# A change to a kernel

A Trainium2 kernel in raw Bass. Each change is traced through the code before it is run; then its result is given, and at the end why.

## The inputs

From the reference program:

~~~python
kernel_name = 'mk_adaln_ffn_d2_seqx_r8_b57a33'
~~~

The reference program's inputs, by name, type and shape:

~~~text
x: float32 [128, 32, 512]
cond_128: float32 [128, 128]
fside_S_0: float32 [32]
L0_cond_weight: float32 [32, 8, 9]
L0_cond_c_weight: float32 [32, 128]
L0_ffn_W_gate: float32 [512, 8]
L0_ffn_b_gate: float32 [8]
L0_ffn_W_e: float32 [8, 512, 512]
L0_ffn_b_e: float32 [8, 512]
L1_cond_W0: float32 [128, 128]
L1_cond_b0: float32 [128]
L1_cond_W1: float32 [128, 128]
L1_cond_b1: float32 [128]
L1_cond_W2: float32 [128, 8]
L1_cond_b2: float32 [8]
L1_cond_weight: float32 [8, 32, 32, 1]
L1_cond_bias_k: float32 [8, 32]
L1_ffn_qweight: int32 [64, 512]
L1_ffn_scales: float32 [512, 1]
L1_ffn_zeros: float32 [512, 1]
L1_ffn_bias: float32 [512]
~~~

## The kernel

This version passes the check below. Parts that the changes do not touch are left out, as marked.

~~~python
from contextlib import ExitStack
import numpy as np
import concourse.bass as bass
from concourse import mybir
F32 = mybir.dt.float32
BF16 = mybir.dt.bfloat16
F32R = mybir.dt.float32r
I32 = mybir.dt.int32
U32 = mybir.dt.uint32
ALU = mybir.AluOpType
ACT = mybir.ActivationFunctionType
AX = mybir.AxisListType
P = 128
N, C, L = 128, 32, 512
SUB = P // C
NG = N // SUB
TAPS, PAD, CG = 9, 4, 8
PH = L // P
B = 32
MH = P // B
SHIFTS = 3
KW = TAPS + 2 * (PH - 1)
E = 8
REGION = P + N * C
NT = (2 * N * C - E) // P + E
SURE = 2 * N * C // P
U = 4
XR = 4
FR = 8
DR = 8
LK = L + 2
NO_PAIR = 1 << 20
EARLY = 8
AHEAD = 4
PRIMED = 4
BLOCKS = N * C // P
RS = B + 2
RK = 2 * B + 6
def live(i, n):
    return not isinstance(i, int) or 0 <= i < n
def wait(eng, sem, value):
    if not isinstance(value, int) or value > 0:
        eng.wait_ge(sem, value)
def stepped(eng, step, first, lo, hi, last):
    assert (hi - lo) % U == 0 and lo % U == 0
    for i in range(first, lo):
        step(i, i % U)
    with eng.Fori(0, (hi - lo) // U) as k:
        base = k * U + lo
        for j in range(U):
            step(base + j, j)
    for i in range(hi, last):
        step(i, i % U)
def unrolled(step, first, last):
    for i in range(first, last):
        step(i, i % U)
def ring_count(i, j, ring):
    return (i - j % ring) * (16 // ring) + 16
def build_program(nc, x, cond, fside, conv_w, ctx_w, w_gate, b_gate, w_e, b_e,
                  w0, b0, w1, b1, w2, b2, mix_w, mix_b, qweight, scales, zeros, bias, out):
    ctx = ExitStack()
    with ctx:
        def sb(name, shape, dt=F32):
            return ctx.enter_context(nc.sbuf_tensor(name, shape, dt))
        def sem(name):
            return ctx.enter_context(nc.semaphore(name))
        def dram(name, shape):
            return nc.dram_tensor(name, shape, F32, kind="Internal").ap()
# ... lines 69 to 76 left out
        we = sb("we", [P, E, PH, L])
        be_bc = sb("be_bc", [P, E, L])
        rows_r = sb("rows_r", [P, N * C], F32R)
        ctx_bc = rows_r[:, :].bitcast(F32)
        token_rows = rows_r[0:RK, :]
        mix_bd = sb("mix_bd", [P, NG, P])
        wq = sb("wq", [P, 4, L], F32R)
        scale_bc = sb("scale_bc", [P, L])
        zero_bc = sb("zero_bc", [P, L])
        bias_bc = sb("bias_bc", [P, L])
        xt = sb("xt", [P, XR, L])
        ring_a = sb("ring_a", [P, 2, L])
        phases = sb("phases", [P, 2, SUB, P + 2])
# ... lines 90 to 97 left out
        before = sb("before", [P, P], BF16)
# ... lines 99 to 174 left out
        mix_sb = sb("mix_sb", [N, C, C])
        words = sb("words", [P, PH, L], I32)
        wsel = words[0:C, 1:4, :].bitcast(F32).rearrange("o a (b q i) -> o (a b) q i", q=PH, i=C)
        wfull = words[0:C, 0, 0:C * KW].bitcast(F32).rearrange("o (i k) -> o i k", k=KW)
        nib_shift = sb("nib_shift", [P, 1], I32)
        block_i = orow_list[:, 1, 0:BLOCKS * E].rearrange("p (j e) -> p j e", e=E)
        least_n = phases[:, 0, :, :].rearrange("p s l -> p (s l)")[:, 0:BLOCKS * E].rearrange("p (j e) -> p j e", e=E)
        pairs_first = words[:, :, :].bitcast(F32).rearrange("p (a k) n -> p a k n", k=2)
        y_t = we[:, 0, :, :]
        found = we[:, 2:6, :, :].rearrange("p e q n -> p (e q) n").rearrange("p (g k) n -> p g k n", k=2)
# ... lines 185 to 197 left out
        bank = [ctx.enter_context(nc.psum_tensor(f"bank{i}", [P, 512], F32)) for i in range(4)]
        ps_both = ctx.enter_context(nc.psum_tensor("bank45", [P, 2, 512], F32))
        bank += [ps_both[:, 0, :], ps_both[:, 1, :]]
        bank += [ctx.enter_context(nc.psum_tensor(f"bank{i}", [P, 512], F32)) for i in (6, 7)]
# ... lines 202 to 210 left out
        mixb_one = sem("mixb_one")
        mixb_split = sem("mixb_split")
        wfull_zero = sem("wfull_zero")
        convw_in = sem("convw_in")
        cond_in = sem("cond_in")
        fs_in = sem("fs_in")
        gate_in = sem("gate_in")
        gate_ident = sem("gate_ident")
        partial_ready = sem("partial_ready")
        bg_in = sem("bg_in")
        mlp_in = sem("mlp_in")
        q_in = sem("q_in")
        be_in = sem("be_in")
        we_in = sem("we_in")
        x_in = [sem(f"x_in{i}") for i in range(XR)]
        dve_taps = sem("dve_taps")
        act_taps = sem("act_taps")
        wT_done = sem("wT_done")
        wconv_ready = sem("wconv_ready")
        condT_done = sem("condT_done")
        condT_ready = sem("condT_ready")
        ctx_mm = sem("ctx_mm")
        ctx_ready = sem("ctx_ready")
        ctx_out = sem("ctx_out")
        ctx_in = [sem(f"ctx_in{i}") for i in range(2)]
        deq = sem("deq")
        xT_ready = sem("xT_ready")
        ph_done = sem("ph_done")
        ph_ready = sem("ph_ready")
        conv_done = sem("conv_done")
        hT_ready = sem("hT_ready")
        tok_done = sem("tok_done")
        tok_ready = sem("tok_ready")
        logit_ready = sem("logit_ready")
        top_ready = sem("top_ready")
        topi_ready = sem("topi_ready")
        expert_ready = sem("expert_ready")
        chosen1_ready = sem("chosen1_ready")
        chosen_ready = sem("chosen_ready")
        rank_done = sem("rank_done")
        rank_ready = sem("rank_ready")
        base_ready = sem("base_ready")
        row_ready = sem("row_ready")
        rowi_ready = sem("rowi_ready")
        scatter_go = sem("scatter_go")
        scattered = [sem(f"scattered{i}") for i in range(U)]
        table = sem("table")
        early = sem("early")
        tab_done = sem("tab_done")
# ... lines 260 to 273 left out
        scatter2_go = sem("scatter2_go")
        pairs_in = [sem(f"pairs_in{i}") for i in range(FR)]
        first_in = [sem(f"first_in{i}") for i in range(PRIMED)]
        x3_in = [sem(f"x3_in{i}") for i in range(XR)]
        ya_ready = sem("ya_ready")
        y_ready = sem("y_ready")
        mixed_done = sem("mixed_done")
        terms_done = sem("terms_done")
        high_ready = sem("high_ready")
        thigh_ready = sem("thigh_ready")
        low_ready = sem("low_ready")
        tlow_ready = sem("tlow_ready")
        lin_done = sem("lin_done")
        biased_done = sem("biased_done")
        colsum_done = sem("colsum_done")
        scaled_ready = sem("scaled_ready")
        out_ready = sem("out_ready")
        out_out = [sem(f"out_out{i}") for i in range(2)]
        N_CONSTS = 16
        WARM_START = 8
        N_RANK = 10
        N_NIBBLES = N_RANK + 3 + 2 + 4 * 2
        N_DEQ = N_NIBBLES + 3 + 3 + 3
        CTX_FIRST = 2 * P
        zeros_t = orow_list[:, 0, :]
        lo1, hi1 = U, NG // 2
        mlp_first = NG - 2 * U
        snap = hi1
        counted = snap - 1
        N_EARLY = 19
        lo2, hi2 = 2 * U, NT // U * U - 2 * U
        block = ctx.enter_context(nc.Block())
        def filled_by(g):
            return EARLY + E * (g + 2)
        def y_of(g):
            return htok[:, g, :] if g < PRIMED else y_t[:, g % U, :]
        def pick_taps(copy, phases_of, taps_ready):
            for t in range(SHIFTS):
                for p in phases_of:
                    k0 = PH * t - p + PH - 1
                    ins = copy(wsel[:, t * PH + p, :, :], wfull[:, :, k0:k0 + PH].rearrange("o i q -> o q i"))
                ins.then_inc(taps_ready, 1)
        @block.sync
        def _(sp):
            sp.dma_start(cond_sb[:, :], cond).then_inc(cond_in, 16)
            sp.dma_start(cw_sb[:, :], ctx_w).then_inc(cond_in, 16)
            sp.wait_ge(wfull_zero, 1)
            for s in range(C // CG):
                rows = slice(s * CG, (s + 1) * CG)
                sp.dma_start(wfull[rows, rows, PH - 1:PH - 1 + TAPS], conv_w[rows]).then_inc(convw_in, 16)
            for g in range(XR):
                sp.dma_start(xt[:, g, :], x_g[g]).then_inc(x_in[g], 16)
            sp.wait_ge(ctx_ready, 1)
            sp.dma_start(ctx_d, ctx_sb[:, :]).then_inc(ctx_out, 16)
            sp.wait_ge(ctx_out, 16)
            ctx_row = ctx_d.rearrange("(a n) c -> a (n c)", a=1)
            for i, cols in enumerate((slice(0, CTX_FIRST), slice(CTX_FIRST, N * C))):
                sp.dma_start(ctx_bc[:, cols], ctx_row[:, cols].to_broadcast((P, cols.stop - cols.start))).then_inc(ctx_in[i], 16)
            def load_we(e):
                return sp.dma_start(we[:, bass.ds(e, 1), :, :].rearrange("m a p n -> m (a p n)"),
                                    w_e[bass.ds(e, 1)].rearrange("a (m p) n -> m (a p n)", p=PH)).then_inc(we_in, 16)
            def zero_head(e):
                return sp.dma_start(lists_d[bass.ds(e * REGION, P), :], zeros_t).then_inc(head_out, 16)
            sp.wait_ge(consts, N_CONSTS)
            load_we(0)
            zero_head(0)
            with sp.Fori(0, NG // XR - 1) as k:
                for j in range(XR):
                    sp.wait_ge(xT_ready, k * XR + j + 1)
                    sp.dma_start(xt[:, j, :], x_g[bass.ds(k * XR + XR + j, 1)].rearrange("a p l -> p (a l)")).then_inc(x_in[j], 16)
                load_we(k + 1)
                zero_head(k + 1)
            sp.wait_ge(early, N_EARLY)
            for j, s in enumerate(scattered):
                sp.wait_ge(s, 32 * len(range(j, counted, U)))
            row_reg = sp.alloc_register("row_reg")
            def list_step(s, j):
                a = s + U
                if live(a, NT):
                    ja = j
                    if isinstance(a, int) and a == EARLY:
                        sp.wait_ge(head_out, 16 * E)
                        for i, scat in enumerate(scattered):
                            sp.wait_ge(scat, 32 * len(range(i, NG, U)))
                        sp.wait_ge(tab_ready, 2)
                    if isinstance(a, int) and a < EARLY:
                        sp.reg_load(row_reg, tab_early[0:1, 0, a:a + 1])
                    else:
                        sp.reg_load(row_reg, tab[0:1, bass.ds(a - EARLY, 1)])
                    row = sp.snap(row_reg, min_val=0, max_val=E * REGION - P)
                    if isinstance(a, int) and a < XR:
                        sp.wait_ge(xT_ready, NG - XR + a + 1)
                    else:
                        wait(sp, lT_ready, a - XR + 1)
                        wait(sp, pair_ready, a - XR + 1)
                    for mh in range(MH):
                        sp.dma_start(xt[mh * B:(mh + 1) * B, ja, :].rearrange("r (h n) -> r h n", h=MH),
                                     lists_d[bass.ds(row, P), mh * P:(mh + 1) * P].rearrange("(h r) n -> r h n", r=B)
                                     ).then_inc(list_in[ja], 16)
                    sp.dma_start(keys[:, ja, :], lists_d[bass.ds(row, P), L:LK]).then_inc(list_in[ja], 16)
            for s in range(-U, lo2):
                list_step(s, s % U)
            for g in range(PRIMED):
                sp.dma_start(htok[:, g, :], x_g[g]).then_inc(x3_in[g % XR], 16)
            stepped(sp, list_step, lo2, lo2, hi2 - U, NT - U)
            def load_x(a):
                sp.dma_start(xt[:, a % XR, :], x_g[a]).then_inc(x3_in[a % XR], 16)
            def load_pairs(a):
                sp.dma_start(found[:, a % FR, :, :], pairs_g[a]).then_inc(pairs_in[a % FR], 16)
            sp.wait_ge(lT_ready, NT)
            for g in range(PRIMED, PRIMED + XR):
                load_x(g)
            sp.wait_ge(exp_done, NT)
            for g in range(PRIMED, PRIMED + FR):
                if filled_by(g - 1) < NT:
                    for i, done in enumerate(result_out):
                        sp.wait_ge(done, 16 * len(range(i, min(filled_by(g), NT), U)))
                load_pairs(g)
            def row_step(g, j):
                sp.wait_ge(out_ready, g + 1)
                sp.dma_start(out_g[g], orow[:, j % 2, :]).then_inc(out_out[j % 2], 16)
                a, b = g + PRIMED + XR, g + PRIMED + FR
                if live(a, NG):
                    sp.wait_ge(ya_ready, a - XR + 1)
                    load_x(a)
                if live(b, NG):
                    sp.wait_ge(y_ready, b - FR + 1)
                    load_pairs(b)
# ... lines 402 to 405 left out
        def _(pool):
# ... lines 407 to 435 left out
            for dst, src in ((w0_sb[:, :], w0), (w1_sb[:, :], w1), (w2_sb[:, :], w2),
                             (b0_sb[:, :], b0.rearrange("(n a) -> n a", a=1)),
                             (b1_sb[:, :], b1.rearrange("(n a) -> n a", a=1)),
                             (b2_bc[:, :], b2.rearrange("(a e) -> a e", a=1).to_broadcast((P, E))),
                             (mixw_sb, mix_w.rearrange("k o i a -> k (o i a)")),
                             (mixb_w[:, :], mix_b)):
                pool.dma_start(dst, src).then_inc(mlp_in, 16)
            pool.memset(mix_bd[:, :, :], 0.0).then_inc(mixbd_zero, 1)
            def scatter_step(g, j):
                wait(pool, tok_ready, g + 1)
                wait(pool, key_ready, g + 1)
                wait(pool, rowi_ready, g + 1)
                pool.sem_inc(scatter_go, 1)
                for k in range(2):
                    pool.indirect_dma_start(lists_d, bass.IndirectOffsetOnAxis(ap=row_i[:, j, k:k + 1], axis=0),
                                            token_list[:, j, :], None, bounds_check=E * REGION - 1,
                                            oob_is_err=False).then_inc(scattered[j], 16)
            stepped(pool, scatter_step, 0, lo1, hi1, NG)
            pool.memset(token_rows.bitcast(F32), 1.0).then_inc(mixb_one, 1)
            for s in range(NT):
                pool.wait_ge(result_ready, s + 1)
                pool.wait_ge(pair_ready, s + 1)
                if s == EARLY:
                    for i, done in enumerate(result_out):
                        pool.wait_ge(done, 16 * len(range(i, EARLY, U)))
                pool.sem_inc(scatter2_go, 1)
                pool.indirect_dma_start(pairs_d, bass.IndirectOffsetOnAxis(ap=pair_i[:, s % DR:s % DR + 1], axis=0),
                                        ring_b[:, s % U, :], None, bounds_check=2 * N * C - 1,
                                        oob_is_err=False).then_inc(result_out[s % U], 16)
                for g in range(PRIMED):
                    if s == filled_by(g) + 2:
                        pool.wait_ge(deq, N_DEQ)
                        for i, done in enumerate(result_out):
                            pool.wait_ge(done, 16 * len(range(i, filled_by(g), U)))
                        wait(pool, y_ready, g - 1)
                        pool.dma_start(pairs_first[:, g % 2, :, :], pairs_g[g]).then_inc(first_in[g], 16)
        @block.scalar
        def _(act):
            act.dma_start(fs_bc[:, :], fside.rearrange("(a c) -> a c", a=1).to_broadcast((P, C))).then_inc(fs_in, 16)
            act.wait_ge(ident_ready, 2)
            act.copy(g0[:, 0:1], ident[:, 0:1])
            act.wait_ge(convw_in, 16 * (C // CG))
            pick_taps(act.copy, range(PH // 2, PH), act_taps)
            def step1(g, j):
                a = g + 1
                if live(a, NG):
                    wait(act, ph_done, a + 1)
                    wait(act, conv_done, a - 1)
                    act.copy(phases[:, (j + 1) % 2, :, 1:P + 1].rearrange("k s (h l) -> k h s l", h=MH),
                             ps_ph[:, :].rearrange("k (h s l) -> k h s l", h=MH, s=SUB)).then_inc(ph_ready, 1)
                b = g - 2
                if live(b, NG):
                    jb = (j - 2) % U
                    wait(act, expert_ready, b + 1)
                    act.copy(token_list[:, jb, L:LK],
                             expert_of[:, bass.ds(b, 1), 0:2].rearrange("p a k -> p (a k)")).then_inc(key_ready, 1)
                a = g - 1
                if live(a, NG):
                    ja = (j - 1) % U
                    wait(act, partial_ready, a + 1)
                    wait(act, scattered[ja], (a - ja) * (32 // U))
                    rows = htok[:, ja, :].rearrange("t (h b q l) -> t b q h l", h=MH, b=2, q=2)
                    for b in range(2):
                        ins = act.copy(rows[:, b, :, :, :],
                                       ps_both[:, b, 0:2 * (E + P)].rearrange("t (q n) -> t q n", q=2)[:, :, E:].rearrange("t q (h l) -> t q h l", h=MH))
                    ins.then_inc(tok_ready, 1)
                if isinstance(g, int) and g == -1:
                    act.dma_start(bg_bc[:, :], b_gate.rearrange("(a e) -> a e", a=1).to_broadcast((P, E))).then_inc(bg_in, 16)
                    act.dma_start(scale_bc[:, :], scales.rearrange("n a -> a n").to_broadcast((P, L))).then_inc(q_in, 16)
                    act.dma_start(zero_bc[:, :], zeros.rearrange("n a -> a n").to_broadcast((P, L))).then_inc(q_in, 16)
                    act.dma_start(bias_bc[:, :], bias.rearrange("(a n) -> a n", a=1).to_broadcast((P, L))).then_inc(q_in, 16)
                if isinstance(g, int) and g == lo1 - 1:
                    for r in range(8):
                        act.dma_start(words[r:P:8, :, :], qweight.rearrange("(q w) n -> w q n", q=PH)).then_inc(q_in, 16)
                    act.dma_start(be_bc[:, :, :].rearrange("p e n -> p (e n)"),
                                  b_e.rearrange("(a e) n -> a (e n)", a=1).to_broadcast((P, E * L))).then_inc(be_in, 16)
                if isinstance(g, int) and g >= mlp_first:
                    if g == mlp_first:
                        act.wait_ge(mlp_in, 16 * 8)
                        act.wait_ge(mlp_mm, 1)
                        act.activation(g0[:, :], ps_misc[:, 0:N], ACT.Gelu, bias=b0_sb[:, 0:1]).then_inc(mlp_ev, 1)
                    if g == mlp_first + 1:
                        act.wait_ge(mlp_mm, 2)
                        act.activation(g1[:, :], ps_misc[:, 0:N], ACT.Gelu, bias=b1_sb[:, 0:1]).then_inc(mlp_ev, 1)
                    if g == mlp_first + 3:
                        act.wait_ge(mlp_ev, 5)
                        act.activation(att_x[:, :], att[:, :], ACT.Exp, accum_out=att_s[:, 0:1]).then_inc(mlp_ev, 1)
            act.wait_ge(pads_ready, 2)
            stepped(act, step1, -1, lo1, hi1, NG + 2)
            act.wait_ge(mlp_mm, 7)
            def step2(s, j):
                a = s
                if live(a, NT):
                    wait(act, sum_ready, a + 1)
                    wait(act, result_out[j], (a - j) * (16 // U))
                    act.activation(ring_b[:, j, :], ring_a[:, j % 2, :], ACT.Relu, scale=0.5).then_inc(result_ready, 1)
            def store_mix():
                act.wait_ge(mlp_ev, 11)
                act.wait_ge(mixb_split, 3)
                act.dma_start(mixb_d[0], mixb_hi[:, :].bitcast(F32)).then_inc(mix_out, 16)
                act.dma_start(mixb_d[1], mixb_lo[:, :].bitcast(F32)).then_inc(mix_out, 16)
                act.dma_start(mix_d, mix_sb[:, :, :]).then_inc(mix_out, 16)
            def load_mix():
                act.wait_ge(mixbd_zero, 1)
                act.wait_ge(mix_out, 48)
                act.wait_ge(mixb_one, 1)
                for half in range(2):
                    pair = 2 * B + 2 * half
                    act.dma_start(token_rows[pair:pair + 2, :].bitcast(F32),
                                  mixb_d[half:half + 1].rearrange("a n c -> a (n c)").to_broadcast((2, N * C))).then_inc(mix_in, 16)
                for s in range(SUB):
                    rows = slice(s * C, (s + 1) * C)
                    act.dma_start(mix_bd[rows, :, rows],
                                  mix_d.rearrange("(g s) i o -> s i g o", s=SUB)[s]).then_inc(mix_in, 16)
            for s in range(lo2):
                step2(s, s % U)
                if s == 6:
                    store_mix()
            for s in range(lo2, 12):
                step2(s, s % U)
                if s == 8:
                    load_mix()
            def step3(g, j):
                if live(g, NG):
                    wait(act, terms_done, g + 1)
                    act.copy(token_rows[0:RS, g * P:(g + 1) * P], ps_terms[j % 2][0:RS, 0:P]).then_inc(thigh_ready, 1)
                a = g + 1
                if live(a, NG):
                    ja = (j + 1) % 2
                    wait(act, mixed_done, a + 1)
                    wait(act, lin_done, a - 1)
                    act.copy(high[:, ja, :], ps_mix[ja][:, :]).then_inc(high_ready, 1)
            stepped(act, step2, 12, 12, hi2, hi2)
            for s in range(hi2, NT):
                step2(s, s % U)
                if s == 60:
                    step3(-1, U - 1)
                if s == 63:
                    step3(0, 0)
            unrolled(step3, 1, NG)
        @block.vector
        def _(dve):
            def transpose_x(a, ja):
                wait(dve, x_in[ja], ring_count(a, ja, XR))
                wait(dve, ph_done, a - 1)
                dve.transpose(ring_a[:, ja % 2, :].rearrange("m (h q i) -> m q h i", h=MH, q=PH),
                              xt[:, ja, :].rearrange("c (h l q) -> c q h l", h=MH, q=PH)).then_inc(xT_ready, 1)
            dve.memset(wfull[:, :, :], 0.0).then_inc(wfull_zero, 1)
            dve.wait_ge(condT_done, 2)
# ... lines 585 to 596 left out
            def deq_step(ins):
                deqs[0] += 1
                ins.then_inc(deq, 1)
                dve.wait_ge(deq, deqs[0])
            def odd_even():
                deq_step(dve.tensor_scalar(odd_i[:, :], lane_i[:, :], 1, None, ALU.bitwise_and))
                deq_step(dve.tensor_copy(odd[:, :], odd_i[:, :]))
                deq_step(dve.tensor_scalar(even[:, :], odd[:, :], -1.0, 1.0, ALU.mult, ALU.add))
            def nibble_shifts():
                dve.wait_ge(q_in, 16 * (8 + 3))
                deq_step(dve.tensor_scalar(nib_shift[:, :], lane_i[:, :], 7, None, ALU.bitwise_and))
                deq_step(dve.tensor_scalar(nib_shift[:, :], nib_shift[:, :], 2, None, ALU.logical_shift_left))
            def nibbles(first):
                nibble = orow[:, 1, :].bitcast(I32)
                for q in (first, first + 1):
                    deq_step(dve.tensor_scalar(nibble, words[:, q, :], nib_shift[:, 0:1], 15, ALU.logical_shift_right, ALU.bitwise_and))
                    deq_step(dve.tensor_copy(wq[:, q, :], nibble))
            def rank_masks():
                deq_step(dve.tensor_scalar(ones_r[:, :], zero_row[:, :], 1.0, None, ALU.add))
                deq_step(dve.tensor_scalar(cls_i[:, :], lane_i[:, :], 1, None, ALU.logical_shift_right))
                deq_step(dve.tensor_copy(cls_p[:, :], cls_i[:, :]))
                deq_step(dve.tensor_scalar(term[:, 3:4], cls_p[:, :], 0.0, -1.0, ALU.is_equal, ALU.mult))
                deq_step(dve.tensor_scalar(term[:, 0:1], cls_p[:, :], float(B // 2), -1.0, ALU.is_equal, ALU.mult))
                deq_step(dve.tensor_tensor(term[:, 0:1], term[:, 0:1], term[:, 3:4], ALU.add))
                deq_step(dve.tensor_scalar(term[:, 1:2], cls_p[:, :], float(B), None, ALU.is_equal))
                deq_step(dve.tensor_scalar(term[:, 3:4], cls_p[:, :], float(B + 1), None, ALU.is_equal))
                deq_step(dve.tensor_tensor(term[:, 1:2], term[:, 1:2], term[:, 3:4], ALU.add))
                deq_step(dve.tensor_scalar(term[:, 2:3], cls_p[:, :], float(B + 2), None, ALU.is_equal))
            full = words[0:RK, 0, :].bitcast(F32)
            full_high = orow[0:RK, 1, :]
            full_low = orow[0:RK, 0, :]
            def rank_sums():
                dve.wait_ge(colsum_done, 1)
                deq_step(dve.tensor_tensor(full, ps_low[0][0:RK, :], scale_bc[0:RK, :], ALU.mult))
                deq_step(dve.scalar_tensor_tensor(full, zero_bc[0:RK, :], float(-L), full, ALU.mult, ALU.add))
                deq_step(dve.tensor_scalar(full, full, term[0:RK, 1:2], None, ALU.mult))
            def rank_rows():
                deq_step(dve.scalar_tensor_tensor(full, zero_bc[0:RK, :], term[0:RK, 0:1], full, ALU.mult, ALU.add))
                deq_step(dve.scalar_tensor_tensor(full, bias_bc[0:RK, :], term[0:RK, 2:3], full, ALU.mult, ALU.add))
                deq_step(dve.tensor_copy(full_high.bitcast(F32R), full))
            def rank_split():
                deq_step(dve.tensor_tensor(full_low, full, full_high, ALU.subtract))
                deq_step(dve.tensor_scalar(full, full_high, even[0:RK, 0:1], None, ALU.mult))
                deq_step(dve.scalar_tensor_tensor(terms_w[:, :], full_low, odd[0:RK, 0:1], full, ALU.mult, ALU.add))
            transpose_x(1, 1)
            dve.wait_ge(consts, N_CONSTS)
            dve.wait_ge(bg_in, 16)
            def mix_softmax(step):
                if step == 3:
                    dve.wait_ge(mlp_mm, 3)
                    dve.tensor_tensor(att_n[:, :], ps_misc[:, 0:E], b2_bc[:, :], ALU.add).then_inc(mlp_ev, 1)
                    dve.wait_ge(mlp_ev, 3)
                    dve.tensor_reduce(att_m[:, :], att_n[:, :], AX.X, ALU.max).then_inc(mlp_ev, 1)
                    dve.wait_ge(mlp_ev, 4)
                    dve.tensor_scalar(att[:, :], att_n[:, :], att_m[:, 0:1], None, ALU.subtract).then_inc(mlp_ev, 1)
                if step == 4:
                    dve.wait_ge(mlp_ev, 6)
                    dve.reciprocal(att_r[:, :], att_s[:, :]).then_inc(mlp_ev, 1)
                    dve.wait_ge(mlp_ev, 7)
                    dve.tensor_scalar(att_n[:, :], att_x[:, :], att_r[:, 0:1], None, ALU.mult).then_inc(mlp_ev, 1)
                if step == 5:
                    dve.wait_ge(mlp_mm, 4)
                    dve.tensor_copy(attT[:, :], ps_misc[0:E, 0:N]).then_inc(mlp_ev, 1)
            def step1(g, j):
                a, b = g - 1, g - 2
                ja, jb = (j - 1) % U, (j - 2) % U
                if isinstance(g, int) and g in (0, 2):
                    dve.wait_ge(ctx_in[g // 2], 16)
                if isinstance(g, int) and g >= mlp_first:
                    mix_softmax(g - mlp_first)
                if live(g, NG):
                    wait(dve, conv_done, g + 1)
                    wait(dve, tok_done, g - 1)
                    dve.tensor_tensor(hT[:, j % 2, :].rearrange("m (p s o) -> m s p o", p=PH, s=SUB),
                                      ps_conv[j % 2][:, :].rearrange("m (s p o) -> m s p o", s=SUB, p=PH),
                                      ctx_bc[:, bass.ds(g * P, P)].rearrange("m (s a o) -> m s a o", s=SUB, a=1).to_broadcast((P, SUB, PH, C)),
                                      ALU.add).then_inc(hT_ready, 1)
                if live(g + 2, NG):
                    transpose_x(g + 2, (j + 2) % U)
                if live(a, NG):
                    wait(dve, tok_done, a + 1)
                    dve.tensor_reduce(partial[:, :], ps_both[:, :, 0:2 * (E + P)].rearrange("t b (q n) -> t b q n", q=2)[:, :, :, 0:E].rearrange("t b q e -> t e b q"),
                                      AX.XY, ALU.add).then_inc(partial_ready, 1)
                if live(b, NG):
                    wait(dve, rank_done, b + 1)
                    wait(dve, base_ready, b)
                    dve.tensor_tensor(rank[:, :], ps_rank[:, 0:E], base[:, :], ALU.add).then_inc(rank_ready, 1)
                if live(a, NG):
                    wait(dve, partial_ready, a + 1)
                    dve.tensor_tensor(logit[:, :], partial[:, :], bg_bc[:, :], ALU.add).then_inc(logit_ready, 1)
                if live(a, NG):
                    wait(dve, logit_ready, a + 1)
                if live(b, NG):
                    wait(dve, rank_ready, b + 1)
                    dve.tensor_tensor(base[:, :], base[:, :], ps_rank[:, E:2 * E], ALU.add).then_inc(base_ready, 1)
                if live(a, NG):
                    dve.max(top[:, :], logit[:, :]).then_inc(top_ready, 1)
                    wait(dve, top_ready, a + 1)
                if live(b, NG):
                    for k in range(2):
                        dve.scalar_tensor_tensor(picked[:, k, :], iota_e[:, :], expert_of[:, bass.ds(b, 1), 1 + k:2 + k].rearrange("p a k -> p (a k)"),
                                                 rank[:, :], ALU.is_equal, ALU.mult,
                                                 accum_out=row_of[:, bass.ds(b, 1), k:k + 1].rearrange("p a k -> p (a k)")).then_inc(row_ready, 1)
                if live(a, NG):
                    dve.max_index(topi[:, :], top[:, :], logit[:, :]).then_inc(topi_ready, 1)
                if live(b, NG):
                    wait(dve, row_ready, 2 * b + 2)
                    wait(dve, scattered[jb], (b - jb) * (32 // U))
                    dve.tensor_scalar(row_i[:, jb, :], row_of[:, bass.ds(b, 1), :].rearrange("p a k -> p (a k)"), 0.0, None, ALU.add).then_inc(rowi_ready, 1)
                if live(a, NG):
                    wait(dve, topi_ready, a + 1)
                    dve.tensor_scalar(expert_of[:, bass.ds(a, 1), 1:3].rearrange("p a k -> p (a k)"), topi[:, 0:2], 0.0, None, ALU.add).then_inc(expert_ready, 1)
                    wait(dve, expert_ready, a + 1)
                    e1, e2 = (expert_of[:, bass.ds(a, 1), 1 + k:2 + k].rearrange("p a k -> p (a k)") for k in range(2))
                    dve.tensor_scalar(chosen1[:, :], iota_e[:, :], e1, None, ALU.is_equal).then_inc(chosen1_ready, 1)
                    wait(dve, chosen1_ready, a + 1)
                    wait(dve, rank_done, a - 3)
                    dve.scalar_tensor_tensor(chosen[:, ja, :], iota_e[:, :], e2, chosen1[:, :], ALU.is_equal, ALU.add).then_inc(chosen_ready, 1)
            n_early = [0]
            def early_op(*stage):
                for ins in stage:
                    ins.then_inc(early, 1)
                n_early[0] += len(stage)
            def early_wait():
                dve.wait_ge(early, n_early[0])
            def early_table(step):
# ... lines 723 to 747 left out
                if step == 8:
                    early_wait()
                    early_op(dve.tensor_tensor(early_mask[:, :, :], early_start[:, :].rearrange("p (a e) -> p a e", a=1).to_broadcast((P, EARLY, E)),
                                               slot_e[:, :, :], ALU.is_le))
                    early_wait()
                    early_op(dve.tensor_tensor(early_prod[:, :, :], early_mask[:, :, :],
                                               early_step[:, :].rearrange("p (a e) -> p a e", a=1).to_broadcast((P, EARLY, E)), ALU.mult))
                if step == 9:
                    early_wait()
# ... lines 757 to 763 left out
            def step1_late(g, j):
                step1(g, j)
                if snap <= g <= snap + 10:
                    early_table(g - snap)
            def transpose_list(a, ja):
                wait(dve, list_in[ja], (a - ja) * (80 // XR) + 80)
                wait(dve, exp_done, a - AHEAD + 1)
                dve.transpose(lT[:, ja, :].rearrange("m (p h r) -> m h p r", p=PH, h=MH),
                              xt[:, ja, :].rearrange("r (h p l) -> r h p l", h=MH, p=PH)).then_inc(lT_ready, 1)
                wait(dve, result_out[ja], 16 * ((a - DR - ja) // U + 1))
                dve.scalar_tensor_tensor(pair_i[:, a % DR:a % DR + 1], keys[:, ja, 1:2], slot_expert[:, a:a + 1],
                                         keys[:, ja, 0:1], ALU.not_equal, ALU.add).then_inc(pair_ready, 1)
            def add_bias(s, j):
                if isinstance(s, int) and s < EARLY:
                    expert = dve.value_load(tab_early[0:1, 1, s:s + 1], min_val=0, max_val=E - 1)
                else:
                    expert = dve.value_load(tab[1:2, bass.ds(s - EARLY, 1)], min_val=0, max_val=E - 1)
                wait(dve, exp_done, s + 1)
                wait(dve, result_ready, s - 1)
                dve.tensor_tensor(ring_a[:, j % 2, :], ps_exp[j % 2][:, :],
                                  be_bc[:, bass.ds(expert, 1), :].rearrange("p a n -> p (a n)"), ALU.add).then_inc(sum_ready, 1)
            stepped(dve, step1, 0, lo1, hi1, hi1)
            for g in range(hi1, NG - 2):
                step1_late(g, g % U)
            assert n_early[0] == N_EARLY
            early_wait()
            transpose_list(0, 0)
            step1(NG - 2, (NG - 2) % U)
            transpose_list(1, 1)
            step1(NG - 1, (NG - 1) % U)
            dve.wait_ge(tok_done, NG - 1)
            transpose_list(2, 2)
            step1(NG, NG % U)
            dve.wait_ge(tok_done, NG)
            transpose_list(3, 3)
            dve.wait_ge(be_in, 16)
            add_bias(0, 0)
            step1(NG + 1, (NG + 1) % U)
            add_bias(1, 1)
            n = [0]
            def then(*stage):
                for ins in stage:
                    ins.then_inc(table, 1)
                n[0] += len(stage)
                dve.wait_ge(table, n[0])
            dve.wait_ge(base_ready, NG)
            then(dve.scalar_tensor_tensor(tint[:, :], base[:, :], float(P - 1), region[:, :], ALU.add, ALU.subtract))
            then(dve.tensor_scalar(tshift[:, :], tint[:, :], 7, None, ALU.logical_shift_right))
            then(dve.tensor_tensor(late_n[:, :], tshift[:, :], early_taken[:, :], ALU.subtract))
            then(dve.tensor_tensor(least_n, late_n[:, :].rearrange("p (a e) -> p a e", a=1).to_broadcast((P, BLOCKS, E)), block_i, ALU.min),
                 dve.scalar_tensor_tensor(offs[:, :], late_n[:, :], float(-P), base[:, :], ALU.mult, ALU.add))
            then(dve.tensor_reduce(below[:, :], least_n, AX.X, ALU.add))
            then(dve.scalar_tensor_tensor(below_ok[:, :], below[:, :], lane[:, 0:1], one_row[:, :], ALU.is_le, ALU.mult, accum_out=block_at[:, :]),
                 dve.tensor_scalar(used[:, :], below[:, BLOCKS - 1:BLOCKS], lane[:, 0:1], None, ALU.is_gt))
            transpose_list(4, 0)
            add_bias(2, 2)
            then(dve.tensor_scalar(prefix[:, 0, E:], late_n[:, :], block_at[:, 0:1], None, ALU.is_gt),
                 dve.scalar_tensor_tensor(least[:, :], late_n[:, :], block_at[:, 0:1], one_row[:, 0:E], ALU.min, ALU.mult, accum_out=blocks_done[:, :]))
            then(dve.tensor_tensor(prefix[:, 1, E:], prefix[:, 0, E:], prefix[:, 0, E - 1:2 * E - 1], ALU.add),
                 dve.tensor_tensor(turn[:, :], lane[:, :], blocks_done[:, :], ALU.subtract))
# ... lines 824 to 837 left out
            def copy_mix(k):
                dve.wait_ge(mlp_mm, 5 + k)
                src = ps_kernels[k][:, :].rearrange("n (o i) -> n i o", i=C)
                dve.tensor_copy(mix_sb[:, :, k * 16:k * 16 + 16], src).then_inc(mlp_ev, 1)
            def split_mix_bias():
                dve.wait_ge(mlp_mm, 7)
                dve.tensor_copy(mixb_sb[:, :], ps_misc[:, 0:C]).then_inc(mixb_split, 1)
                dve.tensor_copy(mixb_hi[:, :], ps_misc[:, 0:C]).then_inc(mixb_split, 1)
                dve.wait_ge(mixb_split, 2)
                dve.tensor_tensor(mixb_lo[:, :], mixb_sb[:, :], mixb_hi[:, :].bitcast(F32), ALU.subtract).then_inc(mixb_split, 1)
# ... lines 848 to 855 left out
            def step2(s, j):
                if live(s + AHEAD - 2, NT):
                    transpose_list(s + AHEAD - 2, (j + AHEAD - 2) % U)
                if isinstance(s, int) and s in side_work:
                    side_work[s]()
                if live(s, NT):
                    add_bias(s, j)
            def step3(g, j):
# ... lines 864 to 869 left out
                if PRIMED <= a < NG:
                    wait(dve, x3_in[ja], ring_count(a, ja, XR))
                    wait(dve, pairs_in[a % FR], (a - PRIMED) // FR * 16 + 16)
                    wait(dve, out_ready, a - 3)
                    dve.tensor_tensor(y_t[:, ja, :], xt[:, ja, :], found[:, a % FR, 0, :], ALU.add).then_inc(ya_ready, 1)
                if live(c, NG):
                    wait(dve, lin_done, c + 1)
                    scaled = ps_lin[c % U][:, :]
                    dve.tensor_tensor(scaled, scaled, scale_bc[:, :], ALU.mult).then_inc(scaled_ready, 1)
                if PRIMED <= a < NG:
                    wait(dve, ya_ready, a + 1)
# ... lines 881 to 891 left out
            def first_y(g):
                def add_pairs():
                    dve.wait_ge(x3_in[g % XR], 16)
                    dve.wait_ge(first_in[g], 16)
                    dve.tensor_tensor(htok[:, g, :], htok[:, g, :], pairs_first[:, g % 2, 0, :], ALU.add).then_inc(ya_ready, 1)
                    dve.wait_ge(ya_ready, g + 1)
                    dve.scalar_tensor_tensor(htok[:, g, :], htok[:, g, :], 1.0, pairs_first[:, g % 2, 1, :], ALU.mult, ALU.add,
                                             accum_out=ysum[:, g:g + 1]).then_inc(y_ready, 1)
                return add_pairs
            def first_low():
                dve.wait_ge(mix_in, 16 * (2 + SUB))
                step3(-1, U - 1)
# ... lines 904 to 911 left out
        def _(pe):
            def warm_up(times):
                for _ in range(times):
                    pe.transpose(bank[0][:, 0:P], ident[:, :], ident[:, :])
            def transpose_phases(a, ja):
                wait(pe, xT_ready, a + 1)
                wait(pe, ph_ready, a)
                for h in range(MH):
                    mm = pe.transpose(ps_ph[:, h * P:(h + 1) * P], ring_a[:, ja % 2, h * P:(h + 1) * P], ident[:, :])
                mm.then_inc(ph_done, 1)
# ... lines 922 to 955 left out
            def count_ranks(a, ja):
                wait(pe, chosen_ready, a + 1)
                wait(pe, base_ready, a)
                pe.matmul(ps_rank[:, 0:E], before[:, :], chosen[:, ja, :], start=True, stop=True)
                pe.matmul(ps_rank[:, E:2 * E], ones[:, :], chosen[:, ja, :], start=True, stop=True).then_inc(rank_done, 1)
            def gate_and_rows(a, ja):
                wait(pe, hT_ready, a + 1)
                wait(pe, partial_ready, a)
                wait(pe, tok_ready, a)
                if isinstance(a, int) and a == 0:
                    pe.wait_ge(gate_in, 16)
                    pe.wait_ge(gate_ident, PH)
                    pe.wait_ge(consts, N_CONSTS)
                for p in range(PH):
                    cols = slice(p % 2 * (E + P), (p % 2 + 1) * (E + P))
                    mm = pe.matmul(ps_both[:, p // 2, cols], hT[:, ja % 2, p * P:(p + 1) * P], wg[:, p, :], start=True, stop=True)
                mm.then_inc(tok_done, 1)
            def step1(g, j):
                if live(g, NG):
                    wait(pe, ph_ready, g + 1)
                    wait(pe, hT_ready, g - 1)
                    if isinstance(g, int) and g == 0:
                        pe.wait_ge(wconv_ready, SHIFTS)
                    for s in range(SUB):
                        for t in range(SHIFTS):
                            mm = pe.matmul(ps_conv[j % 2][:, s * P:(s + 1) * P], phases[:, j % 2, s, t:t + P],
                                           wconv[:, t, :, :].rearrange("k p o -> k (p o)"),
                                           start=(t == 0), stop=(t == SHIFTS - 1))
                    mm.then_inc(conv_done, 1)
                if live(g + 1, NG):
                    transpose_phases(g + 1, j + 1)
                for_rank = (count_ranks, g - 2, (j - 2) % U)
                for_gate = (gate_and_rows, g - 1, (j - 1) % U)
                last = isinstance(g, int) and g == NG
                for part, a, ja in (for_gate, for_rank) if last else (for_rank, for_gate):
                    if live(a, NG):
                        part(a, ja)
                if isinstance(g, int) and g >= mlp_first:
                    mix_layers(g - mlp_first)
            stepped(pe, step1, 0, lo1, hi1, NG)
            def product(s, j):
                if isinstance(s, int) and s < EARLY:
                    expert = pe.value_load(tab_early[0:1, 1, s:s + 1], min_val=0, max_val=E - 1)
                else:
                    expert = pe.value_load(tab[1:2, bass.ds(s - EARLY, 1)], min_val=0, max_val=E - 1)
                wait(pe, lT_ready, s + 1)
                wait(pe, sum_ready, s - 1)
                for p in range(PH):
                    mm = pe.matmul(ps_exp[j % 2][:, :], lT[:, j, p * P:(p + 1) * P],
                                   we[:, bass.ds(expert, 1), p, :].rearrange("m a n -> m (a n)"),
                                   start=(p == 0), stop=(p == PH - 1))
                mm.then_inc(exp_done, 1)
            def step2(s, j):
                if isinstance(s, int) and s >= SURE:
                    in_use = pe.value_load(tab[2:3, s - EARLY:s - EARLY + 1], min_val=0, max_val=1)
                    with pe.If(in_use > 0):
                        product(s, j)
                    with pe.Else():
                        pe.wait_ge(exp_done, s)
                        pe.wait_ge(lT_ready, s + 1)
                        pe.sem_inc(exp_done, 1)
                else:
                    product(s, j)
                if isinstance(s, int) and s == 15:
                    pe.wait_ge(deq, N_NIBBLES)
                    for q in range(PH):
                        mm = pe.matmul(ps_low[0][0:RK, :], ones_r[:, :], wq[:, q, :], start=(q == 0), stop=(q == 3))
                    mm.then_inc(colsum_done, 1)
# ... lines 1024 to 1034 left out
            pe.transpose(ps_misc[0:3, 256:256 + P], tab_f[:, :], ident[:, :]).then_inc(tab_done, 1)
            pe.matmul(ps_misc[:, 256 + P:256 + 2 * P], tab_f[:, 1:2].to_broadcast((P, P)), ident[:, :], start=True, stop=True).then_inc(tab_done, 1)
            for s in range(5, EARLY):
                product(s, s % U)
            pe.wait_ge(tab_ready, 2)
            def mix_group(a):
                wait(pe, y_ready, a + 1)
                wait(pe, low_ready, a - 1)
                for q in range(4):
                    mm = pe.matmul(ps_mix[a % 2][:, q * P:(q + 1) * P], y_of(a)[:, q * P:(q + 1) * P],
                                   mix_bd[:, a, :], start=True, stop=True)
                mm.then_inc(mixed_done, 1)
            def sum_terms(a):
                wait(pe, tlow_ready, a - 1)
                pe.matmul(ps_terms[a % 2][0:RS, 0:P], ysum[:, a % FR:a % FR + 1].to_broadcast((P, RS)),
                          mix_bd[:, a, :], start=True, stop=True).then_inc(terms_done, 1)
            def step3(g, j):
# ... lines 1052 to 1087 left out
_INS = ['x', 'cond_128', 'fside_S_0', 'L0_cond_weight', 'L0_cond_c_weight', 'L0_ffn_W_gate', 'L0_ffn_b_gate',
# ... lines 1089 to 1091 left out
def kernel(**inputs):
# ... lines 1093 to 1096 left out
    for name in _INS:
        a = np.ascontiguousarray(inputs[name])
        arrays[f"in_{name}"] = a
        args.append(nc.dram_tensor(f"in_{name}", a.shape, mybir.dt.from_np(a.dtype), kind="ExternalInput").ap())
    result = nc.dram_tensor("out", (N, C, L), F32, kind="ExternalOutput").ap()
# ... lines 1102 to 1105 left out
~~~

## The check

Each version is built for the chip and then run in the instruction-level simulator with its race detector on. The run must end, and the outputs must be finite and agree with the reference within bounds. A version can fail by a data race, a semaphore race, a deadlock, NaN or inf, wrong values, a read of memory that it has not written, or a refusal by the build. The simulator fills memory that was never written with NaN and refuses most reads of bytes that still belong to an earlier tile.

## Change 1, to the kernel above

~~~diff
--- before.py
+++ after.py
@@ -232,7 +232,7 @@
         ctx_mm = sem("ctx_mm")
         ctx_ready = sem("ctx_ready")
         ctx_out = sem("ctx_out")
-        ctx_in = [sem(f"ctx_in{i}") for i in range(2)]
+        ctx_in = [sem(f"ctx_in{i}") for i in range(3)]
         deq = sem("deq")
         xT_ready = sem("xT_ready")
         ph_done = sem("ph_done")
@@ -295,6 +295,7 @@
         N_NIBBLES = N_RANK + 3 + 2 + 4 * 2
         N_DEQ = N_NIBBLES + 3 + 3 + 3
         CTX_FIRST = 2 * P
+        CTX_PIECE = U * P
         zeros_t = orow_list[:, 0, :]
         lo1, hi1 = U, NG // 2
         mlp_first = NG - 2 * U
@@ -327,7 +328,7 @@
             sp.dma_start(ctx_d, ctx_sb[:, :]).then_inc(ctx_out, 16)
             sp.wait_ge(ctx_out, 16)
             ctx_row = ctx_d.rearrange("(a n) c -> a (n c)", a=1)
-            for i, cols in enumerate((slice(0, CTX_FIRST), slice(CTX_FIRST, N * C))):
+            for i, cols in enumerate((slice(0, CTX_FIRST), slice(CTX_FIRST, CTX_PIECE))):
                 sp.dma_start(ctx_bc[:, cols], ctx_row[:, cols].to_broadcast((P, cols.stop - cols.start))).then_inc(ctx_in[i], 16)
             def load_we(e):
                 return sp.dma_start(we[:, bass.ds(e, 1), :, :].rearrange("m a p n -> m (a p n)"),
@@ -338,7 +339,11 @@
             load_we(0)
             zero_head(0)
             with sp.Fori(0, NG // XR - 1) as k:
+                cols = bass.ds(k * CTX_PIECE + CTX_PIECE, CTX_PIECE)
                 for j in range(XR):
+                    if j == 2:
+                        sp.wait_ge(xT_ready, k * XR + 3)
+                        sp.dma_start(ctx_bc[:, cols], ctx_row[:, cols].to_broadcast((P, CTX_PIECE))).then_inc(ctx_in[2], 16)
                     sp.wait_ge(xT_ready, k * XR + j + 1)
                     sp.dma_start(xt[:, j, :], x_g[bass.ds(k * XR + XR + j, 1)].rearrange("a p l -> p (a l)")).then_inc(x_in[j], 16)
                 load_we(k + 1)
@@ -501,14 +506,10 @@
                     ins.then_inc(tok_ready, 1)
                 if isinstance(g, int) and g == -1:
                     act.dma_start(bg_bc[:, :], b_gate.rearrange("(a e) -> a e", a=1).to_broadcast((P, E))).then_inc(bg_in, 16)
-                    act.dma_start(scale_bc[:, :], scales.rearrange("n a -> a n").to_broadcast((P, L))).then_inc(q_in, 16)
-                    act.dma_start(zero_bc[:, :], zeros.rearrange("n a -> a n").to_broadcast((P, L))).then_inc(q_in, 16)
-                    act.dma_start(bias_bc[:, :], bias.rearrange("(a n) -> a n", a=1).to_broadcast((P, L))).then_inc(q_in, 16)
-                if isinstance(g, int) and g == lo1 - 1:
-                    for r in range(8):
-                        act.dma_start(words[r:P:8, :, :], qweight.rearrange("(q w) n -> w q n", q=PH)).then_inc(q_in, 16)
-                    act.dma_start(be_bc[:, :, :].rearrange("p e n -> p (e n)"),
-                                  b_e.rearrange("(a e) n -> a (e n)", a=1).to_broadcast((P, E * L))).then_inc(be_in, 16)
+                if isinstance(g, int) and hi1 + 2 <= g < hi1 + 6:
+                    e = slice((g - hi1 - 2) * 2, (g - hi1 - 2) * 2 + 2)
+                    act.dma_start(be_bc[:, e, :].rearrange("p e n -> p (e n)"),
+                                  b_e[e].rearrange("(a e) n -> a (e n)", a=1).to_broadcast((P, 2 * L))).then_inc(be_in, 16)
                 if isinstance(g, int) and g >= mlp_first:
                     if g == mlp_first:
                         act.wait_ge(mlp_in, 16 * 8)
@@ -549,6 +550,13 @@
                                   mix_d.rearrange("(g s) i o -> s i g o", s=SUB)[s]).then_inc(mix_in, 16)
             for s in range(lo2):
                 step2(s, s % U)
+                act.dma_start(words[s:P:8, :, :], qweight.rearrange("(q w) n -> w q n", q=PH)).then_inc(q_in, 16)
+                if s == 1:
+                    act.dma_start(scale_bc[:, :], scales.rearrange("n a -> a n").to_broadcast((P, L))).then_inc(q_in, 16)
+                if s == 3:
+                    act.dma_start(zero_bc[:, :], zeros.rearrange("n a -> a n").to_broadcast((P, L))).then_inc(q_in, 16)
+                if s == 5:
+                    act.dma_start(bias_bc[:, :], bias.rearrange("(a n) -> a n", a=1).to_broadcast((P, L))).then_inc(q_in, 16)
                 if s == 6:
                     store_mix()
             for s in range(lo2, 12):
@@ -662,6 +670,8 @@
                 ja, jb = (j - 1) % U, (j - 2) % U
                 if isinstance(g, int) and g in (0, 2):
                     dve.wait_ge(ctx_in[g // 2], 16)
+                elif j == 0 and live(g, NG):
+                    wait(dve, ctx_in[2], g * (16 // U))
                 if isinstance(g, int) and g >= mlp_first:
                     mix_softmax(g - mlp_first)
                 if live(g, NG):
@@ -796,7 +806,7 @@
             step1(NG, NG % U)
             dve.wait_ge(tok_done, NG)
             transpose_list(3, 3)
-            dve.wait_ge(be_in, 16)
+            dve.wait_ge(be_in, 16 * 4)
             add_bias(0, 0)
             step1(NG + 1, (NG + 1) % U)
             add_bias(1, 1)
~~~

### Trace

1. The diff, hunk by hunk.
 - `ctx_in` grows from 2 to 3 semaphores.
 - `CTX_PIECE = U * P` = 512 is new.
 - SP's second context load shrinks to columns 256..511 of `ctx_bc`.
 - SP's `Fori` gains a broadcast load of 512 columns per trip into `ctx_bc`, counted on `ctx_in[2]`, with an extra wait on `xT_ready`.
 - ACT step1 loses the scale, zero, bias and `words` loads, and `be_bc` becomes four loads of two experts each.
 - ACT's loop `for s in range(lo2)` gains the eight `words` loads and the three broadcasts, all on `q_in`.
 - DVE step1 gains `wait(dve, ctx_in[2], g * (16 // U))`.
 - DVE's `be_in` target becomes 64.

2. Coverage of `ctx_bc`. NG = 32, so `sp.Fori(0, NG // XR - 1)` runs k = 0..6. The piece starts at k*512+512: k=0 writes 512..1023, k=3 writes 2048..2559, k=6 writes 3584..4095. With 0..255 and 256..511 before the loop, all 4096 columns are written once. The last piece ends exactly at N*C, so nothing is out of bounds. Source and destination have equal shapes [128, 512] in F32, since `ctx_bc` is the F32 bitcast of `rows_r`. `load_we` already moves between two `bass.ds` addresses on this queue, so the form is legal.

3. Does DVE wait before each read? `step1(g)` reads columns g*128..g*128+127.
 - g=0 waits `ctx_in[0]` and g=2 waits `ctx_in[1]`, which covers g=0..3.
 - In the `Fori`, j==0 falls at g = 4, 8, 12, asking 16, 32, 48.
 - Unrolled, g = 16, 20, 24, 28 ask 64, 80, 96, 112.
 - Piece k serves g = 4k+4..4k+7, and the count at its first reader is 16(k+1). At g=28 that is 7*16 = 112, which is all seven loads.
 - g=32 has j==0, but `live(g, NG)` is false and it does not read the context.
 
 In the loop, `isinstance(g, int)` is false, so the `elif` is taken as intended. Every read has its piece behind it, provided the count cannot be mixed between loads.

4. Can two loads in flight share `ctx_in[2]`? The Trainium skill's DMA page warns that a count can be filled by early completions of a later DMA. Load k follows `sp.wait_ge(xT_ready, k * XR + 3)`. For k=1 this is 7, the transpose of a=6. Transposes 0 and 1 precede the loop (the visible `transpose_x(1, 1)` and its predecessor), and `transpose_x(g + 2, ...)` then gives a=6 in step1(4). That call comes after the wait for 16 at the head of step1(4). So load 1 is issued only after load 0 has fully landed and been observed. For k=6 the value is 27, a=26, in step1(24), after the wait for 96 = six loads. At most one load is outstanding on this semaphore at each wait. The extra `wait_ge` repeats the value of the ordinary wait for j=2.

5. Does that wait close a cycle? step1(4) needs piece 0, whose load needs `xT_ready` 3, the transpose a=2 made in step1(0). step1(8) needs piece 1, whose load needs `xT_ready` 7 from step1(4). Before that, SP passes j=0 and j=1 of trip 1 at values 5 and 6, from step1(2) and step1(3). Each dependence points backwards. The x load for j=2 sits behind a DMA issue only. No cycle here.

6. The later user of the same bytes: `pool.memset(token_rows.bitcast(F32), 1.0)` covers partitions 0..69 of all columns. Pool first passes `rowi_ready` up to NG, incremented by DVE in step1(33), after the wait for 112 and after the `hT_ready` adds whose results fed the last groups. The final context load and its readers are therefore ordered ahead of the memset.

7. `be_bc`. ACT's unrolled step1 covers g = 16..33. The condition `hi1 + 2 <= g < hi1 + 6` selects 18, 19, 20, 21, with e = 0:2, 2:4, 4:6, 6:8. `b_e[e]` is [2, 512], flattened to [1, 1024] and broadcast; the destination is [128, 1024]. Four increments make 64, and DVE's `dve.wait_ge(be_in, 16 * 4)` precedes `add_bias(0, 0)`, the first printed reader. Waiting for the total leaves no partial count to misread.

8. `words` and the broadcasts. lo2 = 8, so s = 0..7 gives `words[s:P:8]` for all eight residues, and s = 1, 3, 5 give scale, zero and bias. The total is 11*16 = 176, equal to `dve.wait_ge(q_in, 16 * (8 + 3))`. All removed loads reappear with the same sources and destinations.

9. Old contents of `words`: `wfull` and `wsel` alias it, read for the taps. The loads now start after step2(0), far after the convolutions that consumed the taps, so moving them later only adds distance. The next printed users are `nibbles` (behind the `q_in` wait in `nibble_shifts`), then `full` and `pairs_first` after the nibbles. `scale_bc`, `zero_bc` and `bias_bc` are read in `rank_sums`, `rank_rows` and step3, after the same DVE wait.

10. Could DVE block on `q_in` before ACT can issue the last load? ACT issues residue 7 after step2(7), which waits `sum_ready` 8, i.e. `add_bias(7)`. A `nibble_shifts` in DVE's `side_work` at s ≤ 7 would precede that add and hang. The `side_work` table is in left-out lines, so its key is not visible. What is printed: ACT's `store_mix` at s == 6 needs `mlp_ev` 11 and `mixb_split` 3, so the two `copy_mix` calls and `split_mix_bias` take early steps. PE asks `N_NIBBLES` only after product(15), and the nibbles count after ten rank masks and three odd/even steps. These place the nibbles plausibly at s between 8 and 15, but the key itself stays open. No printed line shows a hang.

11. Neighbours on ACT: the new DMA issues follow `step2(s)` and carry no waits. `store_mix` still runs at s == 6, and its semaphores are unaffected. One added semaphore and no added SBUF are small growth.

12. Forecast: the riskiest printed access is the rolling context load on a shared semaphore. It is closed by `sp.wait_ge(xT_ready, k * XR + 3)` together with the DVE wait at j==0. The remaining doubt is the hidden `side_work` key against the delayed `q_in` loads, which would be a hang. The printed lines point to a pass.

Verdict before the run: it passes the check (chance of passing: 82 in 100).

### Result

The version passed the check. It also gave the right result on a Trainium2 chip.

## Why change 1 passed

A near version failed with a semaphore race:

~~~text
SemaphoreRace: DVE (I-2571) waits for semaphore $132 ctx_in1 >= 16, which can be met by SP (I-67) (incremented it to 16) and also by SP (I-89) (incremented it to 32): on hardware the wait may pass after either.
~~~

From that version to this one:

~~~diff
--- before.py
+++ after.py
@@ -233,5 +233,5 @@
         ctx_ready = sem("ctx_ready")
         ctx_out = sem("ctx_out")
-        ctx_in = [sem(f"ctx_in{i}") for i in range(2)]
+        ctx_in = [sem(f"ctx_in{i}") for i in range(3)]
         deq = sem("deq")
         xT_ready = sem("xT_ready")
@@ -341,7 +341,8 @@
             with sp.Fori(0, NG // XR - 1) as k:
                 cols = bass.ds(k * CTX_PIECE + CTX_PIECE, CTX_PIECE)
-                sp.wait_ge(xT_ready, k * XR + 1)
-                sp.dma_start(ctx_bc[:, cols], ctx_row[:, cols].to_broadcast((P, CTX_PIECE))).then_inc(ctx_in[1], 16)
                 for j in range(XR):
+                    if j == 2:
+                        sp.wait_ge(xT_ready, k * XR + 3)
+                        sp.dma_start(ctx_bc[:, cols], ctx_row[:, cols].to_broadcast((P, CTX_PIECE))).then_inc(ctx_in[2], 16)
                     sp.wait_ge(xT_ready, k * XR + j + 1)
                     sp.dma_start(xt[:, j, :], x_g[bass.ds(k * XR + XR + j, 1)].rearrange("a p l -> p (a l)")).then_inc(x_in[j], 16)
@@ -671,5 +672,5 @@
                     dve.wait_ge(ctx_in[g // 2], 16)
                 elif j == 0 and live(g, NG):
-                    wait(dve, ctx_in[1], g * (16 // U) + 16)
+                    wait(dve, ctx_in[2], g * (16 // U))
                 if isinstance(g, int) and g >= mlp_first:
                     mix_softmax(g - mlp_first)
~~~

The easiest place to break is the rolling context load, because several loads count on one semaphore. The near version put them on `ctx_in[1]`, which already counted the pre-loop load, and issued the first after `xT_ready` 1. Transpose 0 gives that value before DVE's wait for `ctx_in[1]` at g=2. The message says a wait for 16 can be met by the increment to 16 or to 32; the pair is likely that g=2 wait, the pre-loop load and trip 0's load.

Here `ctx_in[1]` is incremented once. The loop loads use `ctx_in[2]`, and `sp.wait_ge(xT_ready, k * XR + 3)` spaces them. For k=1 it asks 7, given by the transpose of a=6 in step1(4), after DVE has passed its wait for 16. For k=6 it asks 27, from step1(24), after the wait for 96. So each load starts only once DVE has seen the previous one land, and the g=28 wait asks 112, seven loads.

The deciding rule is the message's: a wait must not be meetable by an increment that it does not count and that is ordered neither after the wait nor after the increments it counts. The Trainium skill's DMA page gives the hardware reason: loads in flight on one semaphore can fill each other's count.

The trace in hindsight. The forecast was right. Step 4 decided it: load k is issued only after DVE has passed the wait for load k-1. Step 3's counts hold on recount: 16, 32 and 48 in the loop, then 64, 80, 96 and 112. Steps 5 and 6 hold too. Step 10 rested on the left-out `side_work` keys and guessed "s between 8 and 15"; the completed runs settle that the moved `q_in` loads cause no hang, though the keys stay unseen. Step 3 gave `ctx_in[1]` only the g=2 wait but did not say that sharing it with the loop would race; the near version's message shows that.

To carry over. When a bulk load is split into loop trips counted on one semaphore and the consumer waits trip by trip, not once for the total, check that each trip is issued only after something the consumer does past its wait for the previous trip, or after the previous trip's increments, and that the same holds for any earlier load's wait that shares that semaphore.
